# A change to a kernel

A Trainium2 kernel in raw Bass. Each change is traced through the code before it is run; then its result is given, and at the end why.

## The inputs

From the reference program:

~~~python
kernel_name = 'mk_conv_seq_d1_conv_nchw256_r4_248427'
_drawn_inputs = setup_inputs
def setup_inputs(seed: int=0):
    np.random.seed(seed)
    _w = jnp.asarray
    def _rec_inputs():
        import jax
        import jax.numpy as jnp
        _gk = jax.random.key(seed)
        x = 7.22e-05 + 1 * jax.random.normal(jax.random.fold_in(_gk, 1), (8, 64, 16, 16), jnp.float32)
        return x
    x = _rec_inputs()
    def _L0_conv_setup():
        import jax, jax.numpy as jnp
        import numpy as np
        EPS = 1e-05
        GROUPS = 32
        def group_norm(x, w, b):
            B, C, H, W = x.shape
            g = GROUPS
            xr = x.reshape(B, g, C // g, H * W)
            mean = xr.mean(axis=(2, 3), keepdims=True)
            var = xr.var(axis=(2, 3), keepdims=True)
            h = ((xr - mean) / jnp.sqrt(var + EPS)).reshape(B, C, H, W)
            return h * w[None, :, None, None] + b[None, :, None, None]
        key = jax.random.key(seed)
        ks = jax.random.split(key, 7)
        B, C, H, W = (8, 64, 16, 16)
        d = C // 8
        x = jax.random.normal(ks[0], (B, C, H, W), dtype=jnp.float32)
        norm_w = 1.0 + 0.1 * jax.random.normal(ks[1], (C,), dtype=jnp.float32)
        norm_b = 0.1 * jax.random.normal(ks[2], (C,), dtype=jnp.float32)
        s = 1.0 / np.sqrt(C)
        Wq = jax.random.normal(ks[3], (d, C), dtype=jnp.float32) * s
        Wk = jax.random.normal(ks[4], (d, C), dtype=jnp.float32) * s
        Wv = jax.random.normal(ks[5], (C, C), dtype=jnp.float32) * s
        Wproj = jax.random.normal(ks[6], (C, C), dtype=jnp.float32) * s
        gamma = jnp.full((1,), 0.5, dtype=jnp.float32)
        return {'x': x, 'norm_w': norm_w, 'norm_b': norm_b, 'Wq': Wq, 'Wk': Wk, 'Wv': Wv, 'Wproj': Wproj, 'gamma': gamma}
    _L0_conv_all = _L0_conv_setup()
    _L0_conv_in = {k: v for k, v in _L0_conv_all.items() if k in ('norm_w', 'norm_b', 'Wq', 'Wk', 'Wv', 'Wproj', 'gamma')}
    del _L0_conv_all
    return {'x': x, 'L0_conv_norm_w': _L0_conv_in['norm_w'], 'L0_conv_norm_b': _L0_conv_in['norm_b'], 'L0_conv_Wq': _L0_conv_in['Wq'], 'L0_conv_Wk': _L0_conv_in['Wk'], 'L0_conv_Wv': _L0_conv_in['Wv'], 'L0_conv_Wproj': _L0_conv_in['Wproj'], 'L0_conv_gamma': _L0_conv_in['gamma']}
def setup_inputs(seed=0):
    import zlib
    import numpy as np
    out = dict(_drawn_inputs(seed))
    spreads = {}
    factors = {'L0_conv_norm_w': 2.878}
    for name, (base, spread) in spreads.items():
        noise = np.random.default_rng([zlib.crc32(name.encode()), seed]).standard_normal(out[name].shape)
        drawn = base * np.exp(spread * noise) if base else spread * noise
        out[name] = jnp.asarray(drawn.astype(out[name].dtype))
    for name, factor in factors.items():
        out[name] = (out[name] * factor).astype(out[name].dtype)
    return out
~~~

## The kernel

This version passes the check below.

~~~python
from contextlib import ExitStack
import concourse.bass as bass
from concourse import mybir
ALU = mybir.AluOpType
ACT = mybir.ActivationFunctionType
AX_X = mybir.AxisListType.X
F32 = mybir.dt.float32
F32R = mybir.dt.float32r
BF16 = mybir.dt.bfloat16
B, C, HH, WW = 8, 64, 16, 16
N = HH * WW
GROUPS = 32
CPG = C // GROUPS
D = C // 8
EPS = 1e-5
SCALE = float(D) ** -0.5
P = 128
PAIRS = B // 2
QUADS = B // 4
PARTS = 4
ROWS = PARTS * D
NH = N // P
NORM_W, NORM_B, GAMMA, QMASK, KMASK = range(5)
WQ = KMASK + 1
WK = WQ + 2 * ROWS
WV = WK + 2 * ROWS
WPROJ = WV + P
PACK_COLS = WPROJ + P
NORMED_BY_POOL = ()
COPIED_BY_DVE = (1,4)
WARM = (3968, 768, 896, 384)
def build_attention(nc, x, pack, out):
    x_pairs = x.rearrange("(j s) c n -> j (s c) n", s=2)
    out_pairs = out.rearrange("(j s) c n -> j (s c) n", s=2)
    with ExitStack() as ctx:
        def sb(name, shape, dt=F32):
            return ctx.enter_context(nc.sbuf_tensor(name, shape, dt))
        def bank(name):
            return ctx.enter_context(nc.psum_tensor(name, [P, 512], F32))
        def sem(name):
            return ctx.enter_context(nc.semaphore(name))
        X = sb("X", [P, PAIRS, N])
        par = sb("par", [P, PACK_COLS])
        zeros = sb("zeros", [P, 512], BF16)
        neg_half_g = sb("neg_half_g", [P, P])
        ident = sb("ident", [P, P])
        exponent = sb("exponent", [P, 2])
        warm_exp = sb("warm_exp", [P, 1])
        stats = sb("stats", [P, PAIRS, 6])
        mv = sb("mv", [P, PAIRS, 2])
        dev = sb("dev", [P, PAIRS])
        dev2 = sb("dev2", [P, PAIRS])
        var = sb("var", [P, PAIRS])
        neg_mean = sb("neg_mean", [P, PAIRS])
        rstd = sb("rstd", [P, PAIRS])
        mul = sb("mul", [P, PAIRS])
        XC = sb("XC", [P, PAIRS, N])
        H = sb("H", [P, PAIRS, N])
        WU = sb("WU", [P, P])
        QKhi = sb("QKhi", [P, QUADS, 2 * N], F32R)
        Qs = sb("Qs", [P, QUADS, N], F32R)
        Ks = sb("Ks", [P, QUADS, N], F32R)
        WQS = sb("WQS", [P, 2 * ROWS])
        U = sb("U", [P, PAIRS, NH, P])
        negmax = sb("negmax", [P, B, NH])
        den = sb("den", [P, B, NH])
        rec = sb("rec", [P, B, NH])
        E = sb("E", [P, B, NH, N])
        A = sb("A", [P, B, NH, N])
        AT = sb("AT", [P, B, NH, N])
        Y = sb("Y", [P, PAIRS, N])
        bank_t = [bank("t0"), bank("t1")]
        bank_q, bank_k = bank_t
        bank_s = [bank(f"s{i}") for i in range(4)]
        bank_u = bank("bank_u")
        bank_o = bank("bank_o")
        bank_gn = [bank_s[3], bank_s[2]]
        bank_m = bank_o
        last = PAIRS - 1
        outputs = [(p, slice(0, N), (bank_o, bank_u)[p % 2]) for p in range(last)]
        outputs += [(last, slice(0, P), bank_u), (last, slice(P, N), bank_o)]
        x_in = [sem(f"x_in{j}") for j in range(PAIRS)]
        par_in = sem("par_in")
        zeros_set, neg_g_set, ident_set = sem("zeros_set"), sem("neg_g_set"), sem("ident_set")
        exponent_set, wq_scaled, pool_chain = sem("exponent_set"), sem("wq_scaled"), sem("pool_chain")
        stats_done, mv_done, group_stats = sem("stats_done"), sem("mv_done"), sem("group_stats")
        dev_done, dev2_done, var_done, neg_mean_done = sem("dev_done"), sem("dev2_done"), sem("var_done"), sem("neg_mean_done")
        rstd_done, mul_done = sem("rstd_done"), sem("mul_done")
        center_even, center_odd = sem("center_even"), sem("center_odd")
        h_even, h_act = sem("h_even"), sem("h_act")
        wu_ready, wu_kept = sem("wu_ready"), sem("wu_kept")
        qk_ready, qk_high, qk_stacked = sem("qk_ready"), sem("qk_high"), sem("qk_stacked")
        u_ready, u_kept = sem("u_ready"), sem("u_kept")
        s_ready, max_done, exp_done = sem("s_ready"), sem("max_done"), sem("exp_done")
        rec_done, normed = sem("rec_done"), [sem("normed0"), sem("normed1")]
        turned, at_even, at_odd = sem("turned"), sem("at_even"), sem("at_odd")
        pv_ready = sem("pv_ready")
        y_done, y_out = sem("y_done"), sem("y_out")
        block = ctx.enter_context(nc.Block())
        @block.sync
        def _(sp):
            for j in (0, 2):
                sp.dma_start(X[:, j, :], x_pairs[j]).then_inc(x_in[j], 16)
            for j in range(last):
                sp.wait_ge(y_done, j + 1)
                sp.dma_start(out_pairs[j], Y[:, j, :]).then_inc(y_out, 16)
            for h in range(NH):
                tokens = slice(h * P, (h + 1) * P)
                sp.wait_ge(y_done, PAIRS + h)
                sp.dma_start(out_pairs[last][:, tokens], Y[:, last, tokens]).then_inc(y_out, 16)
            sp.wait_ge(y_out, 16 * (last + NH))
        @block.gpsimd
        def _(pool):
            nc.gpsimd.memset(ident[:], 0.0).then_inc(pool_chain, 1)
            nc.gpsimd.memset(neg_half_g[:], -1.0 / CPG).then_inc(pool_chain, 1)
            pool.wait_ge(pool_chain, 1)
            nc.gpsimd.affine_select(out=ident[:], in_=ident[:], compare_op=ALU.not_equal, fill=1.0, base=0,
                                    pattern=[[-1, P]], channel_multiplier=1).then_inc(ident_set, 1)
            blocks = neg_half_g[:].rearrange("p (g c) -> p g c", c=CPG)
            pool.wait_ge(pool_chain, 2)
            nc.gpsimd.affine_select(out=blocks, in_=blocks, compare_op=ALU.is_ge, fill=0.0, base=0,
                                    pattern=[[-CPG, P // CPG], [0, CPG]], channel_multiplier=1).then_inc(pool_chain, 1)
            pool.wait_ge(pool_chain, 3)
            nc.gpsimd.affine_select(out=blocks, in_=blocks, compare_op=ALU.is_ge, fill=0.0, base=CPG - 1,
                                    pattern=[[CPG, P // CPG], [0, CPG]], channel_multiplier=-1).then_inc(neg_g_set, 1)
            nc.gpsimd.memset(exponent[:], -0.5).then_inc(exponent_set, 1)
            pool.wait_ge(exponent_set, 1)
            for q in range(QUADS):
                two = slice(2 * q, 2 * q + 2)
                pool.wait_ge(var_done, q + 1)
                nc.gpsimd.tensor_tensor(rstd[:, two], var[:, two], exponent[:], ALU.pow).then_inc(rstd_done, 1)
                if q == 0:
                    pool.wait_ge(par_in, 16)
                    nc.gpsimd.tensor_scalar(WQS[:], par[:, WQ:WQ + 2 * ROWS], SCALE, None,
                                            ALU.mult).then_inc(wq_scaled, 1)
            pool.wait_ge(mul_done, 2)
            pool.wait_ge(center_even, 2)
            nc.gpsimd.tensor_scalar(H[:, 2, :], XC[:, 2, :], mul[:, 2:3], par[:, NORM_B:NORM_B + 1], ALU.mult,
                                    ALU.add).then_inc(h_even, 1)
            for b, h in NORMED_BY_POOL:
                pool.wait_ge(rec_done, b + 1)
                nc.gpsimd.tensor_scalar(A[:, b, h, :], E[:, b, h, :], rec[:, b, h:h + 1], None,
                                        ALU.mult).then_inc(normed[h], 1)
        @block.scalar
        def _(act):
            for j in (1, 3):
                act.dma_start(X[:, j, :], x_pairs[j]).then_inc(x_in[j], 16)
            act.dma_start(par[:], pack).then_inc(par_in, 16)
            act.wait_ge(zeros_set, 1)
            nc.scalar.activation(warm_exp[:], zeros[:, 0:1], ACT.Exp)
            def keep_high(q, t):
                act.wait_ge(qk_ready, 2 * q + t + 1)
                nc.scalar.copy(QKhi[:, q, t * N:(t + 1) * N], (bank_q, bank_k)[t][:, 0:N]).then_inc(qk_high, 1)
            def norm_odd(q):
                j = 2 * q + 1
                act.wait_ge(mul_done, q + 1)
                act.wait_ge(center_odd, q + 1)
                act.wait_ge(par_in, 16)
                nc.scalar.activation(H[:, j, :], XC[:, j, :], ACT.Identity, bias=par[:, NORM_B:NORM_B + 1],
                                     scale=mul[:, j:j + 1]).then_inc(h_act, 1)
            def center(q):
                j = 2 * q + 1
                act.wait_ge(x_in[j], 16)
                act.wait_ge(neg_mean_done, q + 1)
                nc.scalar.activation(XC[:, j, :], X[:, j, :], ACT.Identity,
                                     bias=neg_mean[:, j:j + 1]).then_inc(center_odd, 1)
            def keep_u(q):
                act.wait_ge(u_ready, q + 1)
                nc.scalar.copy(U[:, 2 * q:2 * q + 2, :, :].rearrange("p j h c -> p (j h c)"), bank_u[:]).then_inc(u_kept, 1)
            def exps(b):
                act.wait_ge(max_done, b + 1)
                for h in range(NH):
                    nc.scalar.activation(E[:, b, h, :], bank_s[b % 4][:, h * N:(h + 1) * N], ACT.Exp,
                                         bias=negmax[:, b, h:h + 1], accum_out=den[:, b, h:h + 1]).then_inc(exp_done, 1)
            def keep_turned(b):
                act.wait_ge(turned, b + 1)
                nc.scalar.copy(AT[:, b, :, :].rearrange("p m n -> p (m n)"),
                               bank_t[b % 2][:]).then_inc((at_even, at_odd)[b % 2], 1)
            def keep_wu():
                act.wait_ge(wu_ready, 1)
                nc.scalar.activation(WU[:], bank_m[:, 0:P], ACT.Copy,
                                     scale=par[:, GAMMA:GAMMA + 1]).then_inc(wu_kept, 1)
            center(0)
            keep_wu()
            norm_odd(0)
            center(1)
            keep_high(0, 0)
            keep_high(0, 1)
            norm_odd(1)
            keep_u(0)
            exps(0)
            exps(1)
            keep_u(1)
            for b in range(2, B):
                exps(b)
                if b - 2 not in COPIED_BY_DVE:
                    keep_turned(b - 2)
            keep_turned(B - 2)
        @block.vector
        def _(dve):
            nc.vector.memset(zeros[:], 0.0).then_inc(zeros_set, 1)
            def channel_stats(j):
                dve.wait_ge(x_in[j], 16)
                nc.vector.bn_stats(stats[:, j, :], X[:, j, :]).then_inc(stats_done, 1)
            def channel_mean_var(j):
                dve.wait_ge(stats_done, j + 1)
                nc.vector.bn_aggr(mv[:, j, :], stats[:, j, :]).then_inc(mv_done, 1)
            def of_quad(q):
                return slice(2 * q, 2 * q + 2), bank_gn[q][:, 0:4].rearrange("p (j t) -> p t j", t=2)
            def group_deviation(q):
                two, neg = of_quad(q)
                dve.wait_ge(group_stats, q + 1)
                nc.vector.tensor_tensor(dev[:, two], neg[:, 0, :], mv[:, two, 0], ALU.add).then_inc(dev_done, 1)
                nc.vector.tensor_copy(neg_mean[:, two], neg[:, 0, :]).then_inc(neg_mean_done, 1)
                dve.wait_ge(dev_done, q + 1)
                nc.vector.tensor_tensor(dev2[:, two], dev[:, two], dev[:, two], ALU.mult).then_inc(dev2_done, 1)
            def group_var(q):
                two, neg = of_quad(q)
                dve.wait_ge(dev2_done, q + 1)
                nc.vector.scalar_tensor_tensor(out=var[:, two], in0=dev2[:, two], scalar=EPS, in1=neg[:, 1, :],
                                               op0=ALU.add, op1=ALU.subtract).then_inc(var_done, 1)
            def center(q):
                j = 2 * q
                dve.wait_ge(neg_mean_done, q + 1)
                nc.vector.tensor_scalar(XC[:, j, :], X[:, j, :], neg_mean[:, j:j + 1], None,
                                        ALU.add).then_inc(center_even, 1)
            def factor(q):
                two = slice(2 * q, 2 * q + 2)
                if q == 0:
                    dve.wait_ge(par_in, 16)
                dve.wait_ge(rstd_done, q + 1)
                nc.vector.tensor_scalar(mul[:, two], rstd[:, two], par[:, NORM_W:NORM_W + 1], None,
                                        ALU.mult).then_inc(mul_done, 1)
            def norm_first():
                dve.wait_ge(center_even, 1)
                dve.wait_ge(mul_done, 1)
                nc.vector.tensor_scalar(H[:, 0, :], XC[:, 0, :], mul[:, 0:1], par[:, NORM_B:NORM_B + 1], ALU.mult,
                                        ALU.add).then_inc(h_even, 1)
            def keep_high(q, t):
                dve.wait_ge(qk_ready, 2 * q + t + 1)
                nc.vector.tensor_copy(QKhi[:, q, t * N:(t + 1) * N], (bank_q, bank_k)[t][:, 0:N]).then_inc(qk_high, 1)
            def stack(q, t):
                dst, src, mask = ((Qs, bank_q, QMASK), (Ks, bank_k, KMASK))[t]
                dve.wait_ge(qk_high, 2 * q + t + 1)
                nc.vector.scalar_tensor_tensor(out=dst[:, q, :], in0=QKhi[:, q, t * N:(t + 1) * N].bitcast(F32),
                                               scalar=par[:, mask:mask + 1], in1=src[:, 0:N],
                                               op0=ALU.mult, op1=ALU.add).then_inc(qk_stacked, 1)
            def row_max(b):
                dve.wait_ge(s_ready, b + 1)
                nc.vector.tensor_reduce(negmax[:, b, :], bank_s[b % 4][:].rearrange("p (h m) -> p h m", h=NH),
                                        AX_X, ALU.max, negate=True).then_inc(max_done, 1)
            def reciprocal(b):
                dve.wait_ge(exp_done, NH * (b + 1))
                nc.vector.reciprocal(rec[:, b, :], den[:, b, :]).then_inc(rec_done, 1)
            def normalize(b):
                dve.wait_ge(rec_done, b + 1)
                for h in range(NH):
                    if (b, h) not in NORMED_BY_POOL:
                        nc.vector.tensor_scalar(A[:, b, h, :], E[:, b, h, :], rec[:, b, h:h + 1], None,
                                                ALU.mult).then_inc(normed[h], 1)
            def keep_turned(b):
                dve.wait_ge(turned, b + 1)
                nc.vector.tensor_copy(AT[:, b, :, :].rearrange("p m n -> p (m n)"), bank_t[b % 2][:]).then_inc((at_even, at_odd)[b % 2], 1)
            def residual(n):
                p, tokens, bank = outputs[n]
                dve.wait_ge(pv_ready, n + 1)
                nc.vector.tensor_tensor(Y[:, p, tokens], bank[:, tokens], X[:, p, tokens],
                                        ALU.add).then_inc(y_done, 1)
            channel_stats(0)
            channel_stats(1)
            channel_mean_var(0)
            channel_mean_var(1)
            channel_stats(2)
            group_deviation(0)
            group_var(0)
            center(0)
            channel_stats(3)
            channel_mean_var(2)
            channel_mean_var(3)
            factor(0)
            norm_first()
            group_deviation(1)
            group_var(1)
            center(1)
            factor(1)
            stack(0, 0)
            stack(0, 1)
            row_max(0)
            row_max(1)
            keep_high(1, 0)
            keep_high(1, 1)
            stack(1, 0)
            stack(1, 1)
            for b in range(B):
                reciprocal(b)
                if b + 2 < B:
                    row_max(b + 2)
                normalize(b)
                if b - 1 in COPIED_BY_DVE:
                    keep_turned(b - 1)
                if b % 2 == 1 and b >= 5:
                    residual(b // 2 - 2)
            keep_turned(B - 1)
            residual(last - 1)
            for h in range(NH):
                residual(last + h)
        @block.tensor
        def _(pe):
            pe.wait_ge(zeros_set, 1)
            def keep_warm(stage, bank):
                left = WARM[stage]
                while left > 0:
                    n = min(left, 512)
                    nc.tensor.matmul(bank[:, 0:n], zeros[:, 0:P], zeros[:, 0:n], start=True, stop=True)
                    left -= n
            def weights_u():
                pe.wait_ge(par_in, 16)
                nc.tensor.matmul(bank_m[:, 0:P], par[:, WV:WV + P], par[:, WPROJ:WPROJ + P], start=True,
                                 stop=True).then_inc(wu_ready, 1)
            def group_stats_of(q):
                if q == 0:
                    pe.wait_ge(neg_g_set, 1)
                pe.wait_ge(mv_done, 2 * q + 2)
                nc.tensor.matmul(bank_gn[q][:, 0:4], neg_half_g[:],
                                 mv[:, 2 * q:2 * q + 2, :].rearrange("p j t -> p (j t)"), start=True,
                                 stop=True).then_inc(group_stats, 1)
            def project_qk(q):
                if q == 0:
                    pe.wait_ge(wq_scaled, 1)
                pe.wait_ge(h_even, q + 1)
                pe.wait_ge(h_act, q + 1)
                if q >= 1:
                    pe.wait_ge(qk_stacked, 2 * q)
                for dst, w in ((bank_q, WQS[:]), (bank_k, par[:, WK:WK + 2 * ROWS])):
                    for i, j in enumerate((2 * q, 2 * q + 1)):
                        mm = nc.tensor.matmul(dst[2 * ROWS * i:2 * ROWS * (i + 1), 0:N], w, H[:, j, :], start=True, stop=True)
                    mm.then_inc(qk_ready, 1)
            def project_u(q):
                if q == 0:
                    pe.wait_ge(wu_kept, 1)
                else:
                    pe.wait_ge(u_kept, q)
                for i, j in enumerate((2 * q, 2 * q + 1)):
                    for h in range(NH):
                        k = (i * NH + h) * P
                        mm = nc.tensor.matmul(bank_u[:, k:k + P], H[:, j, h * P:(h + 1) * P], WU[:], start=True,
                                              stop=True)
                mm.then_inc(u_ready, 1)
            def scores_by_query(p):
                if p % 2 == 0:
                    pe.wait_ge(qk_stacked, p + 2)
                for b in (2 * p, 2 * p + 1):
                    if p >= 2:
                        pe.wait_ge(exp_done, NH * (b - 3))
                    r = ROWS * (b % 4)
                    for h in range(NH):
                        mm = nc.tensor.matmul(bank_s[b % 4][:, h * N:(h + 1) * N],
                                              Qs[r:r + ROWS, b // 4, h * P:(h + 1) * P], Ks[r:r + ROWS, b // 4, :],
                                              start=True, stop=True)
                    mm.then_inc(s_ready, 1)
            def turn_attention(b):
                if b == 0:
                    pe.wait_ge(ident_set, 1)
                    pe.wait_ge(qk_stacked, 2 * QUADS)
                if b >= 2:
                    pe.wait_ge((at_even, at_odd)[b % 2], b // 2)
                for h in range(NH):
                    pe.wait_ge(normed[h], b + 1)
                    for m in range(NH):
                        mm = nc.tensor.transpose(bank_t[b % 2][:, m * N + h * P:m * N + (h + 1) * P],
                                                 A[:, b, h, m * P:(m + 1) * P], ident[:])
                mm.then_inc(turned, 1)
            def weigh_values(n):
                p, tokens, bank = outputs[n]
                pe.wait_ge(at_even, p + 1)
                pe.wait_ge(at_odd, p + 1)
                if p % 2 == 0:
                    pe.wait_ge(u_kept, p // 2 + 1)
                if n == 0:
                    pe.wait_ge(wu_kept, 1)
                if n == 1:
                    pe.wait_ge(u_kept, QUADS)
                if n >= 2:
                    pe.wait_ge(y_done, n - 1)
                for m in range(NH):
                    for i in range(2):
                        mm = nc.tensor.matmul(bank[i * C:(i + 1) * C, tokens], U[:, p, m, i * C:(i + 1) * C],
                                              AT[:, 2 * p + i, m, tokens], start=(m == 0), stop=(m == NH - 1))
                mm.then_inc(pv_ready, 1)
            keep_warm(0, bank_s[0])
            group_stats_of(0)
            keep_warm(1, bank_s[0])
            weights_u()
            keep_warm(2, bank_s[0])
            group_stats_of(1)
            keep_warm(3, bank_s[0])
            project_qk(0)
            project_u(0)
            scores_by_query(0)
            project_qk(1)
            project_u(1)
            scores_by_query(1)
            for p in range(PAIRS):
                if p + 2 < PAIRS:
                    scores_by_query(p + 2)
                turn_attention(2 * p)
                if p == last:
                    turn_attention(2 * p + 1)
                if p >= 1:
                    weigh_values(p - 1)
                if p < last:
                    turn_attention(2 * p + 1)
            for h in range(NH):
                weigh_values(last + h)
def pack_parameters(norm_w, norm_b, Wq, Wk, Wv, Wproj, gamma, np):
    pack = np.zeros((P, PACK_COLS), np.float32)
    part = (np.arange(P) % ROWS) // D
    pack[:, QMASK] = np.where(part >= 2, -1.0, 0.0)
    pack[:, KMASK] = np.where(part % 2 == 1, -1.0, 0.0)
    for s in range(2):
        rows = slice(s * C, (s + 1) * C)
        pack[rows, NORM_W], pack[rows, NORM_B] = norm_w, norm_b
        for part in range(PARTS):
            k = s * ROWS + part * D
            pack[rows, WQ + k:WQ + k + D] = Wq.T
            pack[rows, WK + k:WK + k + D] = Wk.T
        pack[rows, WV + s * C:WV + (s + 1) * C] = Wv
        pack[rows, WPROJ + s * C:WPROJ + (s + 1) * C] = Wproj.T
    pack[:, GAMMA] = gamma[0]
    return pack
def kernel(x, L0_conv_norm_w, L0_conv_norm_b, L0_conv_Wq, L0_conv_Wk, L0_conv_Wv, L0_conv_Wproj, L0_conv_gamma):
    import numpy as np
    import concourse.bacc as bacc
    from concourse.bass_utils import run_bass_kernel_spmd
    x = np.ascontiguousarray(x).reshape(B, C, N)
    pack = pack_parameters(*(np.asarray(v) for v in (L0_conv_norm_w, L0_conv_norm_b, L0_conv_Wq, L0_conv_Wk,
                                                      L0_conv_Wv, L0_conv_Wproj, L0_conv_gamma)), np)
    nc = bacc.Bacc("TRN2", target_bir_lowering=False, num_devices=1)
    arrays = {"x_dram": x, "pack_dram": pack}
    args = [nc.dram_tensor(name, v.shape, F32, kind="ExternalInput").ap() for name, v in arrays.items()]
    out = nc.dram_tensor("out_dram", (B, C, N), F32, kind="ExternalOutput").ap()
    build_attention(nc, *args, out)
    got = run_bass_kernel_spmd(nc, [arrays], core_ids=[0])
    return got.results[0]["out_dram"].reshape(B, C, HH, WW)
~~~

## The check

Each version is built for the chip and then run in the instruction-level simulator with its race detector on. The run must end, and the outputs must be finite and agree with the reference within bounds. A version can fail by a data race, a semaphore race, a deadlock, NaN or inf, wrong values, a read of memory that it has not written, or a refusal by the build. The simulator fills memory that was never written with NaN and refuses most reads of bytes that still belong to an earlier tile.

## Change 1, to the kernel above

~~~diff
--- before.py
+++ after.py
@@ -26,8 +26,9 @@
 WV = WK + 2 * ROWS
 WPROJ = WV + P
 PACK_COLS = WPROJ + P
-NORMED_BY_POOL = ()
-COPIED_BY_DVE = (1,4)
+NORMED_BY_POOL = ((1,1),(3,1),(5,1))
+NORMED_BY_DVE = [(b, h) for b in range(B) for h in range(NH) if (b, h) not in NORMED_BY_POOL]
+COPIED_BY_DVE = ()
 WARM = (3968, 768, 896, 384)
 def build_attention(nc, x, pack, out):
     x_pairs = x.rearrange("(j s) c n -> j (s c) n", s=2)
@@ -92,7 +93,7 @@
         qk_ready, qk_high, qk_stacked = sem("qk_ready"), sem("qk_high"), sem("qk_stacked")
         u_ready, u_kept = sem("u_ready"), sem("u_kept")
         s_ready, max_done, exp_done = sem("s_ready"), sem("max_done"), sem("exp_done")
-        rec_done, normed = sem("rec_done"), [sem("normed0"), sem("normed1")]
+        rec_done, normed_dve, normed_pool = sem("rec_done"), sem("normed_dve"), sem("normed_pool")
         turned, at_even, at_odd = sem("turned"), sem("at_even"), sem("at_odd")
         pv_ready = sem("pv_ready")
         y_done, y_out = sem("y_done"), sem("y_out")
@@ -140,7 +141,7 @@
             for b, h in NORMED_BY_POOL:
                 pool.wait_ge(rec_done, b + 1)
                 nc.gpsimd.tensor_scalar(A[:, b, h, :], E[:, b, h, :], rec[:, b, h:h + 1], None,
-                                        ALU.mult).then_inc(normed[h], 1)
+                                        ALU.mult).then_inc(normed_pool, 1)
         @block.scalar
         def _(act):
             for j in (1, 3):
@@ -257,7 +258,7 @@
                 for h in range(NH):
                     if (b, h) not in NORMED_BY_POOL:
                         nc.vector.tensor_scalar(A[:, b, h, :], E[:, b, h, :], rec[:, b, h:h + 1], None,
-                                                ALU.mult).then_inc(normed[h], 1)
+                                                ALU.mult).then_inc(normed_dve, 1)
             def keep_turned(b):
                 dve.wait_ge(turned, b + 1)
                 nc.vector.tensor_copy(AT[:, b, :, :].rearrange("p m n -> p (m n)"), bank_t[b % 2][:]).then_inc((at_even, at_odd)[b % 2], 1)
@@ -365,7 +366,10 @@
                 if b >= 2:
                     pe.wait_ge((at_even, at_odd)[b % 2], b // 2)
                 for h in range(NH):
-                    pe.wait_ge(normed[h], b + 1)
+                    if (b, h) in NORMED_BY_POOL:
+                        pe.wait_ge(normed_pool, NORMED_BY_POOL.index((b, h)) + 1)
+                    else:
+                        pe.wait_ge(normed_dve, NORMED_BY_DVE.index((b, h)) + 1)
                     for m in range(NH):
                         mm = nc.tensor.transpose(bank_t[b % 2][:, m * N + h * P:m * N + (h + 1) * P],
                                                  A[:, b, h, m * P:(m + 1) * P], ident[:])
~~~

### Trace

1. The diff in order.
 - Constants: `NORMED_BY_POOL` becomes (1,1), (3,1), (5,1). A new list `NORMED_BY_DVE` holds the other 13 pairs. `COPIED_BY_DVE` becomes empty, which touches the AT copies, `at_even` and `at_odd`.
 - Semaphores: the list `normed` of two is replaced by `normed_dve` and `normed_pool`.
 - Pool loop: the increment goes to `normed_pool`.
 - DVE `normalize`: the increment goes to `normed_dve`.
 - PE `turn_attention`: each half waits on the semaphore of its writer, with a count from the list index.

2. Names. `NORMED_BY_DVE` is built at module level from `B` and `NH`, both defined above it. The three old uses of `normed[h]` are all replaced, so no undefined name remains. The semaphore count stays the same, two for two.

3. Does the count on `normed_dve` name the right write? The list order is (0,0),(0,1),(1,0),(2,0),(2,1),(3,0),(4,0),(4,1),(5,0),(6,0),(6,1),(7,0),(7,1). `normalize(b)` runs for b from 0 to 7 and h inside, skipping the Pool pairs, so the increments come in the same order.
 - b=0: waits 1 and 2.
 - b=1: h=0 waits for 3, h=1 waits for `normed_pool` 1.
 - b=3: h=0 has index 5 and waits for 6, h=1 waits for `normed_pool` 2.
 - b=5: h=0 waits for 9, h=1 waits for `normed_pool` 3.
 - b=7: waits 12 and 13, and the total is 13.

 Each semaphore has increments from one engine alone. The Trainium skill's PSUM page calls the VectorE queue strict FIFO, and an increment attached to the instruction fires on its completion. No other increment can stand in for the one awaited.

4. The same question for Pool. Three increments come from Pool. The GPSIMD page warns that Pool instructions do not hold the eight cores together, but an instruction's completion needs all eight. Could increment 2 arrive before increment 1? Each core takes its queue in order and all eight must finish each instruction, so completion 2 implies completion 1.

5. Pool operands. `tensor_scalar(A[:, b, h, :], E[:, b, h, :], rec[:, b, h:h + 1], None, ALU.mult)` has all operands in SBUF and fp32 on 128 partitions, so the PSUM ban is not touched. A pointer scalar on Pool already appears for `H[:, 2, :]`, and a single-op form with `None` appears for `WQS`.

6. Who writes what Pool reads? For b=1 Pool waits `rec_done` 2. DVE raises that on `reciprocal(1)`, which followed `dve.wait_ge(exp_done, NH * (b + 1))`, a wait for 4. The four increments are `exps(0)` and `exps(1)`, so E[1,1] and den[1] are complete. b=3 rests on `rec_done` 4 after `exp_done` 8, and b=5 on 6 after 12. Nothing rewrites E, rec or A for a given b. DVE writes A[b,0] beside it, in disjoint bytes. Pool reads nothing that its own preceding instruction wrote.

7. Two engines on the SBUF port: Pool and DVE may block each other on the shared pair. By the SBUF page that costs time only.

8. The moved copies. ACT now runs exps(2), keep_turned(0), exps(3), keep_turned(1), exps(4), keep_turned(2), exps(5), keep_turned(3), exps(6), keep_turned(4), exps(7), keep_turned(5), then keep_turned(6). DVE still runs `keep_turned(B - 1)`, which is 7. Every b from 0 to 7 is copied once. The removed DVE copies took only their own `turned` waits with them.

9. Could `at_odd` be met by a wrong increment? ACT raises it for b=1, 3, 5 and DVE for 7. The DVE one waits `turned` 8, which follows `turn_attention(7)`, which itself waited `at_odd` 3. So the DVE increment is always the fourth. `at_even` comes only from ACT. `weigh_values(0)` needs 1 and 1: b=0 and b=1. `weigh_values(1)` needs 2 and 2: b=2 and b=3. `weigh_values(2)` needs 3 and 3. The last two need 4 and 4.

10. Banks t0 and t1. `turn_attention(2)` writes t0 after `at_even` 1, so the ACT read for b=0 is over. `turn_attention(3)` writes t1 after `at_odd` 1, now the completion of ACT's copy of b=1. `turn_attention(6)` waits `at_even` 3, which covers b=4, formerly DVE's. First uses of both banks rest on `qk_stacked` 4. No two engines meet in one bank.

11. Did anything lean on DVE having made copies 1 and 4? Bank s reuse rests on `exp_done`: scores for b=4 wait 2, for b=7 wait 8. Those imply the exps and, through `max_done`, the row maxima. bank_o and bank_u reuse rests on `y_done`, `wu_kept` and `u_kept`. None uses the moved copies.

12. Is there a cycle? Start: PE runs scores(2), needing `exp_done` 4, and ACT reaches it before any copy. Then turn(0) and turn(1). Turn(1) needs Pool, which waits only `mul_done`, `center_even` and `rec_done` 2. ACT exps(2) needs `max_done` 3, raised by DVE before `normalize(0)`, with scores 2 ready. Keep_turned(0) then needs turn(0), fed by `normalize(0)`.
 PE scores(3) needs `exp_done` 8, which is exps(3). ACT reaches it after keep_turned(0), already satisfiable by the earlier turn(0). `max_done` 4 comes from DVE at b=1.

13. Middle: ACT keep_turned(1) needs turn(1), earlier on PE than scores(3). PE turn(2) needs `at_even` 1. weigh(0) needs `at_odd` 1, which precedes exps(4) on ACT. Turn(3) needs Pool (3,1) and DVE (3,0). exps(4) needs `max_done` 5, raised at DVE b=2 before its normalize, from scores(2). At DVE b=5 `residual(0)` waits `pv_ready` 1, weigh(0), which depends on nothing later than b=2.

14. End: turn(4) needs `at_even` 2, after exps(4). weigh(1) needs `at_odd` 2, after exps(5), fed by row_max(5) at DVE b=3. exps(6) and exps(7) need row_max at b=4 and b=5, both before `residual(0)`. `residual(1)` at b=7 waits weigh(1), which needs no b=7 work. Turn(6) needs `at_even` 3 after exps(6). Turn(7) needs `at_odd` 3 after exps(7) and `normed_dve` 13, from normalize(7) before `residual(1)`. Then weigh(2) has its `y_done` 1, DVE copies 7, and ACT copies 6. weigh(3) needs `y_done` 2 and weigh(4) needs `y_done` 3, from residuals already reachable. No cycle is formed.

15. Values. Pool's multiply computes the same E times rec. ACT's plain copy of a transpose replaces a DVE copy and already serves other batches. No rounding to a narrower type enters.

16. Weighing. No fault was found in counts, order, banks or operands. The riskiest new access is PE reading A[1,1] written by Pool, closed by `pe.wait_ge(normed_pool, NORMED_BY_POOL.index((b, h)) + 1)`. The forecast is that the version passes.

Verdict before the run: it passes the check (chance of passing: 95 in 100).

### Result

The version passed the check.

## Why change 1 passed

A near version failed with a semaphore race:

~~~text
SemaphoreRace: PE (I-360) waits for semaphore $136 normed1 >= 2, which can be met by Pool (I-89) (incremented it to 2) and also by DVE (I-241) (incremented it to 3): on hardware the wait may pass after either.
~~~

From that version to this one:

~~~diff
--- before.py
+++ after.py
@@ -28,5 +28,6 @@
 PACK_COLS = WPROJ + P
 NORMED_BY_POOL = ((1,1),(3,1),(5,1))
-COPIED_BY_DVE = (1,)
+NORMED_BY_DVE = [(b, h) for b in range(B) for h in range(NH) if (b, h) not in NORMED_BY_POOL]
+COPIED_BY_DVE = ()
 WARM = (3968, 768, 896, 384)
 def build_attention(nc, x, pack, out):
@@ -93,5 +94,5 @@
         u_ready, u_kept = sem("u_ready"), sem("u_kept")
         s_ready, max_done, exp_done = sem("s_ready"), sem("max_done"), sem("exp_done")
-        rec_done, normed = sem("rec_done"), [sem("normed0"), sem("normed1")]
+        rec_done, normed_dve, normed_pool = sem("rec_done"), sem("normed_dve"), sem("normed_pool")
         turned, at_even, at_odd = sem("turned"), sem("at_even"), sem("at_odd")
         pv_ready = sem("pv_ready")
@@ -141,5 +142,5 @@
                 pool.wait_ge(rec_done, b + 1)
                 nc.gpsimd.tensor_scalar(A[:, b, h, :], E[:, b, h, :], rec[:, b, h:h + 1], None,
-                                        ALU.mult).then_inc(normed[h], 1)
+                                        ALU.mult).then_inc(normed_pool, 1)
         @block.scalar
         def _(act):
@@ -258,5 +259,5 @@
                     if (b, h) not in NORMED_BY_POOL:
                         nc.vector.tensor_scalar(A[:, b, h, :], E[:, b, h, :], rec[:, b, h:h + 1], None,
-                                                ALU.mult).then_inc(normed[h], 1)
+                                                ALU.mult).then_inc(normed_dve, 1)
             def keep_turned(b):
                 dve.wait_ge(turned, b + 1)
@@ -366,5 +367,8 @@
                     pe.wait_ge((at_even, at_odd)[b % 2], b // 2)
                 for h in range(NH):
-                    pe.wait_ge(normed[h], b + 1)
+                    if (b, h) in NORMED_BY_POOL:
+                        pe.wait_ge(normed_pool, NORMED_BY_POOL.index((b, h)) + 1)
+                    else:
+                        pe.wait_ge(normed_dve, NORMED_BY_DVE.index((b, h)) + 1)
                     for m in range(NH):
                         mm = nc.tensor.transpose(bank_t[b % 2][:, m * N + h * P:m * N + (h + 1) * P],
~~~

The easiest place to break is the hand-off of `A[:, 1, 1, :]` from Pool to PE, while DVE goes on normalising other halves. In the near version both engines ended with `.then_inc(normed[h], 1)`, and PE waited with `pe.wait_ge(normed[h], b + 1)`. For b=1, h=1 that is `normed1 >= 2`.

DVE had made it 1 for (0,1). Pool (I-89) made it 2, likely for (1,1), and DVE (I-241) made it 3, likely for (2,1). Before (2,1) DVE waits for nothing that depends on Pool's write of (1,1); its only waits on Pool are the earlier `rstd_done` ones. It needs `rec_done` 3, and its own `keep_turned(1)` stands after `normalize(2)`. A late Pool would let DVE supply the second count, and PE would transpose an unwritten half.

Here Pool increments only `normed_pool` and DVE only `normed_dve`. PE waits with `NORMED_BY_POOL.index((b, h)) + 1` or `NORMED_BY_DVE.index((b, h)) + 1`. The list order equals the issue order, so each count names one write: (1,1) is Pool's 1, (3,1) its 2, (5,1) its 3, and (7,1) is DVE's 13.

The rule comes from the message: a wait that two unordered increments can meet is a race. In the earlier passing kernel `NORMED_BY_POOL = ()` left DVE the only incrementer.

On a chip. No chip run of this version is shown, and a pass in the simulator leaves that open.

The trace in hindsight. The forecast was right, and step 3 decided it, with step 4 for Pool. Recounted, its waits 1, 2, 3, 6, 9, 12 and 13 hold.

Step 12 is false where it says Pool "waits only `mul_done`, `center_even` and `rec_done` 2". Pool's queue before that point also waits `pool_chain` up to 3, `exponent_set` 1, `var_done` up to 2 and `par_in` 16. None of these depends on the attention loop, so no cycle follows.

The result settles the doubts on the moved copies and on a cycle. `at_odd` has ACT for b=1, 3, 5 and DVE for b=7, ordered by `turn_attention(7)` as step 9 says.

To carry over. When work guarded by one counting semaphore is split between two engines, check whether the second engine's next increment can arrive before the first engine's. If it can meet the wait in place of the first engine's, and nothing orders it after the first engine's increment or after the wait, add that order or give each engine its own semaphore, with waits equal to the position in that engine's issue order.
